# A change to a kernel

A Trainium2 kernel in raw Bass. Each change is traced through the code before it is run; then its result is given, and at the end why.

## The inputs

From the reference program:

~~~python
kernel_name = 'mk_cond_seq_d4_seqx_r8_4a6dd3'
~~~

The reference program's inputs, by name, type and shape:

~~~text
x: float32 [32, 32, 144]
cond_1152: float32 [32, 144]
L0_cond_qkv_w: float32 [144, 432]
L0_cond_qkv_b: float32 [432]
L0_cond_proj_w: float32 [144, 144]
L0_cond_proj_b: float32 [144]
L0_cond_fc1_w: float32 [144, 576]
L0_cond_fc1_b: float32 [576]
L0_cond_fc2_w: float32 [576, 144]
L0_cond_fc2_b: float32 [144]
L0_cond_ada_w: float32 [144, 864]
L0_cond_ada_b: float32 [864]
L1_cond_w_qkv: float32 [144, 432]
L1_cond_b_qkv: float32 [432]
L1_cond_w_proj: float32 [144, 144]
L1_cond_b_proj: float32 [144]
L1_cond_qn_g: float32 [9]
L1_cond_qn_b: float32 [9]
L1_cond_kn_g: float32 [9]
L1_cond_kn_b: float32 [9]
L1_cond_w1: float32 [144, 576]
L1_cond_b1: float32 [576]
L1_cond_w2: float32 [576, 144]
L1_cond_b2: float32 [144]
L1_cond_w_ada: float32 [144, 864]
L1_cond_b_ada: float32 [864]
L2_cond_P: float32 [144, 64]
L2_cond_W: float32 [2016, 144]
L2_cond_b: float32 [2016]
L3_cond_W_qkv: float32 [144, 432]
L3_cond_b_qkv: float32 [432]
L3_cond_W_proj: float32 [144, 144]
L3_cond_b_proj: float32 [144]
L3_cond_W_fc1: float32 [144, 576]
L3_cond_b_fc1: float32 [576]
L3_cond_W_fc2: float32 [576, 144]
L3_cond_b_fc2: float32 [144]
L3_cond_W_ada: float32 [144, 864]
L3_cond_b_ada: float32 [864]
~~~

## The kernel

This version passes the check below. Parts that the changes do not touch are left out, as marked.

~~~python
from contextlib import ExitStack
from math import factorial
import numpy as np
import concourse.bass as bass
from concourse import mybir
F32 = mybir.dt.float32
ALU = mybir.AluOpType
ACT = mybir.ActivationFunctionType
AX = mybir.AxisListType
P = 128
SEQ, TOK, D = 32, 32, 144
T = SEQ * TOK // P
B = P // TOK
C = D // 2
HEADS, DH = 16, 9
HC = HEADS // 2
QKV = 3 * D
VW = DH + 1
G4 = 4
MLP = 4 * D
MC = 5
HT = T // 2
HTOK = HT * P
R = 64
PAIRS = SEQ // 2
SQUARINGS = 5
# ... lines 27 to 34 stand in the diff
    with ExitStack() as ctx:
        def sb(name, shape):
            return ctx.enter_context(nc.sbuf_tensor(name, shape, F32))
        def sem(name):
            return ctx.enter_context(nc.semaphore(name))
        ps = ctx.enter_context(nc.psum_tensor("ps", [P, 8, 512], F32))
        x = sb("x", [P, T, D])
        xn = sb("xn", [P, T, D])
        xmT = sb("xmT", [P, 2, T * P])
        qkv = sb("qkv", [P, T, QKV])
# ... lines 45 to 47 left out
        vexp = sb("vexp", [P, SEQ, 4, G4 * VW])
        probs = sb("probs", [P, 2, HEADS * TOK])
        probsT = sb("probsT", [P, 2, HEADS * TOK])
        rowmax = sb("rowmax", [P, 2, HEADS])
        rinv = sb("rinv", [P, 2, HEADS])
# ... lines 53 to 55 left out
        hT = sb("hT", [P, MC, T * P])
        gates = sb("gates", [P, NB, T, 2, D])
# ... lines 58 to 62 left out
        qk_sum = sb("qk_sum", [P, 4 * 2 * HEADS])
        qk_mean = sb("qk_mean", [P, 4 * 2 * HEADS])
        qk_rs = sb("qk_rs", [P, 4 * 2 * HEADS])
# ... lines 66 to 69 left out
        ident = sb("ident", [P, P])
# ... lines 71 to 85 left out
        dg = sb("dg", [R, 4])
# ... lines 87 to 89 left out
        UT = sb("UT", [R, D])
        U = sb("U", [C, 2, 2, R])
        sgn = sb("sgn", [P, R])
        EG = sb("EG", [P, 2, PAIRS, R])
        A, A2 = EG[:, 0], EG[:, 1]
        A3 = sb("A3", [P, PAIRS, R])
        EF = sb("EF", [P, 2, PAIRS, R])
        pol = EF[:, 1]
        kexp_flat = kexp[:].rearrange("p a c b h k -> p (a c b h k)")
        rotw = kexp_flat[0:C + 1].rearrange("p (c n) -> p c n", c=2)
        NP = HEADS * HEADS * DH
        prod_qk = kexp_flat[:, 0:NP]
        prod_pv = kexp_flat[:, NP:2 * NP]
# ... lines 103 to 115 stand in the diff
        ld_ada = [sem(f"ld_ada{n}") for n in range(NB)]
        ld_rot, ld_v, st_v = sem("ld_rot"), sem("ld_v"), sem("st_v")
        ld_id, pads_set = sem("ld_id"), sem("pads_set")
        ld_wq = [sem(f"ld_wq{n}") for n in range(NB)]
        ld_w = [sem(f"ld_w{n}") for n in range(NB)]
        silu_done, ones_set, ada_ps, ada_sb = sem("silu_done"), sem("ones_set"), sem("ada_ps"), sem("ada_sb")
        gseq_ps, gseq_sb, gate_ps, gate_sb = sem("gseq_ps"), sem("gseq_sb"), sem("gate_ps"), sem("gate_sb")
        v_ps, v_sb = sem("v_ps"), sem("v_sb")
        dve = sem("dve")
        act_own = sem("act_own")
        pool_own = sem("pool_own")
        gram_ps, w_ready, bc_ps, m_ready = sem("gram_ps"), sem("w_ready"), sem("bc_ps"), sem("m_ready")
        lit_in, lit_ps, lit_sb, ut_ps, ut_ready, u_ps, u_sb = (
            sem(s) for s in ("lit_in", "lit_ps", "lit_sb", "ut_ps", "ut_ready", "u_ps", "u_sb"))
        diag_ready, isd_ready = sem("diag_ready"), sem("isd_ready")
        a_ready, ex_ps, ex_act, ex_dve = sem("a_ready"), sem("ex_ps"), sem("ex_act"), sem("ex_dve")
        stats_ready, rstd_ready, xn_ready = sem("stats_ready"), sem("rstd_ready"), sem("xn_ready")
        xnT_ps, mod_done = sem("xnT_ps"), sem("mod_done")
        qkv_ps, qkv_sb = sem("qkv_ps"), sem("qkv_sb")
        qk_xc, qk_sq, qk_ss, qk_rstd, qk_norm = (sem(s) for s in ("qk_xc", "qk_sq", "qk_ss", "qk_rstd", "qk_norm"))
        v_spread = sem("v_spread")
        qkT_ps, q_sb, k_sb, k_act, k_dve = sem("qkT_ps"), sem("q_sb"), sem("k_sb"), sem("k_act"), sem("k_dve")
# ... lines 138 to 143 stand in the diff
        xT_ps, xT_sb, z_ps, z_sb, y_ps, y_sb, d_ps, x_rot = (
            sem(s) for s in ("xT_ps", "xT_sb", "z_ps", "z_sb", "y_ps", "y_sb", "d_ps", "x_rot"))
        stored = sem("stored")
        LNS = 2 * NB
        ATT = T + 4
        FC2_BANK = (6, 3)
        SPREAD_BANK = (2, 3, 4)
        O_BANK = (2, 3, 3)
        EX0, EX1 = (3, 4), (5, 6)
# ... lines 153 to 202 left out
        def _(pe):
# ... lines 204 to 234 left out
            def chain(steps):
                first, chain_at[0] = chain_at[0], min(chain_at[0] + steps, CHAIN)
                for j in range(first, chain_at[0]):
                    chain_step(j)
            def modulation(n):
# ... lines 240 to 243 left out
                for i, kind in enumerate((0, 1, 3, 4)):
                    for c in range(2):
                        col = kind * D + c * C
                        mm = chunked(ps[0:C, 6, (2 * i + c) * SEQ:(2 * i + c + 1) * SEQ],
                                     lambda kc, k: w[0:k, kc, col:col + C], lambda kc, k: sT[0:k, kc, :],
                                     padded=False)
                mm.then_inc(ada_ps, 1)
                if n >= 1:
                    pe.wait_ge(gseq_sb, n)
                for i, kind in enumerate((2, 5)):
                    mm = chunked(ps[0:SEQ, 5, i * D:(i + 1) * D], lambda kc, k: sT[0:k, kc, :],
                                 lambda kc, k: w[0:k, kc, kind * D:(kind + 1) * D], padded=False)
                mm.then_inc(gseq_ps, 1)
            def spread_gates(i):
                pe.wait_ge(gseq_sb, i // T + 1)
                if i >= 3:
# ... lines 260 to 266 stand in the diff
                    for kc in range(2):
                        k = C + 1 - kc
                        for q in range(B):
                            col = (r * B + q) * 512
                            mm = pe.matmul(ps[32 * q:32 * q + 32, r, :], sT[0:k, kc, :], rotw[0:k, kc, col:col + 512],
                                           start=kc == 0, stop=kc == 1)
                    mm.then_inc(v_ps, 1)
            def pair_products(banks, lhs, rhs, every):
                for first in range(2):
                    for i in range(8):
                        for p in range(2):
                            m = (first ^ p) * 8 + i
                            row = slice(R * p, R * p + R)
                            mm = pe.matmul(ps[row, banks[m // 8], (m % 8) * R:(m % 8 + 1) * R],
                                           lhs(row, m), rhs(row, m), start=True, stop=True)
                        if (first * 8 + i + 1) % every == 0 and (first, i) != (1, 7):
                            chain(1)
                mm.then_inc(ex_ps, 1)
                chain(1)
            def mat(buf):
                return lambda row, m: buf[row, m, :]
            def half_of(buf, i):
                return lambda row, m: buf[row, i, m, :]
            def expm(e):
                if e == 0:
                    pe.wait_ge(gate_sb, NB * T)
# ... lines 293 to 317 stand in the diff
            def ln_transpose(i, h):
                pe.wait_ge(xn_ready, 2 * i + h + 1)
                if i >= 1:
                    pe.wait_ge(mod_done, 2 * i + h - 1)
                if i == 1:
                    pe.wait_ge(ex_act, 2 + SQUARINGS)
                    pe.wait_ge(sub_done, T)
                for t in range(HT * h, HT * h + HT):
                    for c in range(2):
                        mm = pe.transpose(ps[0:C, 2 * h + c, (t % HT) * P:(t % HT + 1) * P],
# ... lines 328 to 362 stand in the diff
                if n == 0:
                    chain(CH_START)
# ... lines 365 to 370 left out
                for t in range(T):
# ... lines 372 to 374 left out
                    if t >= 3:
                        pe.wait_ge(qkv_sb, T * n + t - 2)
                    elif n >= 1:
                        pe.wait_ge(gelu_done, 2 * MC * n)
                        pe.wait_ge(gated2, T * n)
                        if n == 2:
                            pe.wait_ge(x_rot, T)
                    elif t == 1:
# ... lines 383 to 400 stand in the diff
                    if t < 2:
                        pe.wait_ge(v_sb, 2)
                    else:
                        pe.wait_ge(sub_done, t - 1)
                    for d in range(DH):
# ... lines 406 to 413 stand in the diff
                    if n == 1:
                        pe.wait_ge(qk_norm, p // 2 + 1)
                    if p >= 1:
                        pe.wait_ge(k_sb, 4 * na + p)
                    for i in range(2):
                        for c in range(2):
                            for j in range(2):
                                mm = pe.transpose(ps[0:C, 4 + i, (2 * c + j) * P:(2 * c + j + 1) * P],
                                                  qkv[:, 2 * p + j, i * D + c * C:i * D + (c + 1) * C], ident[:, :])
                    mm.then_inc(qkT_ps, 1)
# ... lines 424 to 457 left out
                def o_transpose(t):
# ... lines 459 to 464 left out
                    for c in range(2):
                        mm = pe.transpose(ps[0:C, O_BANK[n], c * P:(c + 1) * P], o[:, t % 2, c * C:(c + 1) * C], ident[:, :])
                    mm.then_inc(oT_ps, 1)
# ... lines 468 to 473 left out
                for st in range(0 if n else ATT):
                    if 0 <= st - 4 < T:
# ... lines 476 to 487 stand in the diff
                        ln_transpose(2 * n + 1, 0)
                if n:
                    qk_transpose(0)
                for st in range(ATT if n else 0):
                    if 0 <= st - 4 < T:
                        project(st - 4)
                    if st < T and st % 2 == 0 and st // 2 + 1 < T // 2:
# ... lines 495 to 508 stand in the diff
                    pe.wait_ge(mod_done, 4 * n + 2 + h + 1)
                    for m in range(MC):
                        i = MC * h + m
                        if i == 3:
                            ln_transpose(2 * n + 1, 1)
                        if i >= 2:
                            pe.wait_ge(gelu_done, 2 * MC * n + i - 1)
                        rows = min(P, MLP - P * m)
                        chunked(ps[0:rows, 4 + i % 2, :], lambda kc, k: w1[0:k, s, kc, m * P:m * P + rows],
                                lambda kc, k: xmT[0:k, kc, HTOK * h:HTOK * (h + 1)]).then_inc(h_ps, 1)
# ... lines 519 to 537 left out
        def _(v):
            own = [0]
            def link(ins):
                own[0] += 1
                ins.then_inc(dve, 1)
                v.wait_ge(dve, own[0])
# ... lines 544 to 601 left out
            def chain(steps):
                first, chain_at[0] = chain_at[0], min(chain_at[0] + steps, CHAIN)
                for j in range(first, chain_at[0]):
                    chain_step(j)
# ... lines 606 to 616 left out
            def expm(e):
                if e == 1:
                    v.wait_ge(ex_act, 1)
                    link(v.tensor_scalar(pol, A2, cf[8], None, ALU.mult))
                    link(v.scalar_tensor_tensor(out=pol, in0=A, scalar=cf[7], in1=pol, op0=ALU.mult, op1=ALU.add))
                    add_eye(pol, cf[6]).then_inc(ex_dve, 1)
                elif e == 2:
                    link(v.tensor_scalar(EF[:, 0], A2, cf[5], None, ALU.mult))
                    link(v.scalar_tensor_tensor(out=EF[:, 0], in0=A, scalar=cf[4], in1=EF[:, 0], op0=ALU.mult, op1=ALU.add))
                    link(add_eye(EF[:, 0], cf[3]))
                    v.wait_ge(ex_ps, 3)
                    v.scalar_tensor_tensor(out=halves(pol), in0=pair_banks(EX0), scalar=-1.0, in1=halves(EF[:, 0]),
                                           op0=ALU.mult, op1=ALU.add).then_inc(ex_dve, 1)
                elif e == 3:
                    v.wait_ge(ex_dve, 2)
                    link(v.scalar_tensor_tensor(out=EF[:, 0], in0=A2, scalar=cf[2], in1=A, op0=ALU.mult, op1=ALU.add))
                    link(add_eye(EF[:, 0], 1.0))
                    v.wait_ge(ex_ps, 4)
                    v.scalar_tensor_tensor(out=halves(EF[:, 0]), in0=pair_banks(EX1), scalar=-1.0, in1=halves(EF[:, 0]),
                                           op0=ALU.mult, op1=ALU.add).then_inc(ex_dve, 1)
                elif e == EXPM - 1:
                    v.wait_ge(ex_ps, 5 + 2 * SQUARINGS - 1)
                    link(v.tensor_copy(halves(A3[:]), pair_banks(EX0)))
                    add_eye(A3, -1.0).then_inc(ex_dve, 1)
            def ln_stats(i, h):
# ... lines 642 to 648 stand in the diff
                    v.wait_ge(x_mid, T * (i // 2) + HT * (h + 1))
                for t in range(HT * h, HT * h + HT):
                    ins = v.bn_stats(bn[:, t, :], x[:, t, :])
                link(ins)
                for t in range(HT * h, HT * h + HT):
                    ins = v.bn_aggr(mv[:, t, :], bn[:, t, :])
                ins.then_inc(stats_ready, 1)
            def ln_apply(i, h):
# ... lines 657 to 659 left out
                for t in range(HT * h, HT * h + HT):
                    ins = v.tensor_scalar(xn[:, t, :], x[:, t, :], mv[:, t, 0:1], rstd[:, t:t + 1],
                                          ALU.subtract, ALU.mult)
                ins.then_inc(xn_ready, 1)
            def modulate(i, h):
# ... lines 665 to 671 left out
                shift = mod[:, n, k, :, b0:b0 + HT * B].unsqueeze(3).to_broadcast([C, 2, HT * B, TOK])
                link(v.tensor_tensor(dst, ps[0:C, 2 * h:2 * h + 2, :].rearrange("p c (b t) -> p c b t", t=TOK),
                                     scale, ALU.mult))
                v.tensor_tensor(dst, dst, shift, ALU.add).then_inc(mod_done, 1)
            for n in range(NB):
                if n == 0:
                    v.wait_ge(gram_ps, 1)
                    v.tensor_copy(W[:], ps[0:R, 7, 0:R]).then_inc(w_ready, 1)
                    v.wait_ge(ld_id, 32)
# ... lines 681 to 686 stand in the diff
                if n != 1:
                    ln_stats(2 * n, 0)
# ... lines 689 to 695 left out
                if n == 0:
                    chain(CH_QKV * HT)
                    v.wait_ge(ld_const, 16 * 4)
                    v.tensor_scalar(kscale[:], kmask[:], gb[:, 2:3], None, ALU.mult)
# ... lines 700 to 728 stand in the diff
                    if na or p >= 2:
                        v.wait_ge(s_ps, T * n + 2 * p - 2)
                    for j in range(K_ACT, HC):
                        dst = kexp[0:C, p % 2, :, :, j, :]
                        src = kT[:].rearrange("p (c b t) -> p c b t", c=2, t=TOK)
                        if n == 1:
                            ins = v.tensor_scalar(dst, src, kscale[:, j:j + 1], kbias[:, j:j + 1], ALU.mult, ALU.add)
# ... lines 736 to 741 stand in the diff
                def shift_scores(t):
                    v.wait_ge(s_ps, T * n + t + 1)
                    s = by_head(ps[:, t % 2, :])
                    v.tensor_reduce(rowmax[:, t % 2, :], s, AX.X, ALU.max).then_inc(max_done, 1)
                    v.wait_ge(max_done, T * n + t + 1)
                    if na >= 0 and (na or t >= 2):
                        v.wait_ge(pT_ps, T * na + t - 1)
                    v.tensor_tensor(by_head(probs[:, t % 2, :]), s,
                                    rowmax[:, t % 2, :].unsqueeze(2).to_broadcast([P, HEADS, keys]),
                                    ALU.subtract).then_inc(sub_done, 1)
                def normalise(t):
                    v.wait_ge(o_ps, T * na + t + 1)
                    acc = ps[:, 6, 0:HEADS * VW].rearrange("p (h d) -> p h d", h=HEADS)
                    link(v.reciprocal(rinv[:, t % 2, :], acc[:, :, DH]))
                    if n or t >= 2:
                        v.wait_ge(oT_ps, T * n + t - 1)
# ... lines 758 to 782 stand in the diff
                    v.wait_ge(pr_ps, T * n + t + 1)
                    if n == 0 and t == 0:
                        v.wait_ge(gate_sb, T * NB)
                    if t >= 4:
                        v.wait_ge(x_mid, T * n + t - 3)
                    elif n:
                        v.wait_ge(x_end, T * n)
                    v.tensor_tensor(delta[:, t % 4, :], ps[:, O_BANK[n], 0:D], gates[:, n, t, 0, :],
                                    ALU.mult).then_inc(gated1, 1)
                def gate2(t):
# ... lines 793 to 797 left out
                    v.tensor_tensor(delta[:, t % 4, :], ps[:, FC2_BANK[t % 2], 0:D], gates[:, n, t, 1, :],
                                    ALU.mult).then_inc(gated2, 1)
# ... lines 800 to 804 left out
                    if st == ATT - 1:
                        modulate(2 * n + 1, 0)
# ... lines 807 to 838 stand in the diff
                ln_apply(2 * n + 1, 1)
                modulate(2 * n + 1, 1)
                chain(MC)
                for t in range(T):
                    gate2(t)
                    chain(1)
# ... lines 845 to 851 left out
        def _(a):
# ... lines 853 to 861 left out
            a.dma_start(wq[0:C + 1, 1], qkv_w[1]).then_inc(ld_wq[1], 16)
            for w, src in ((wp[0:C + 1], proj_w), (w1[0:C + 1], fc1_w), (w2, fc2_w)):
# ... lines 864 to 872 stand in the diff
            def halves(buf):
                return buf.rearrange("p (a m) r -> p a m r", a=2)
            def expm(e):
                if e == 0:
                    a.wait_ge(ex_ps, 1)
                    a.mul(halves(A2), pair_banks(EX0), -1.0).then_inc(ex_act, 1)
                elif e == 1:
                    a.wait_ge(ex_ps, 2)
                    a.copy(halves(A3[:]), pair_banks(EX1)).then_inc(ex_act, 1)
                elif e == 4:
                    a.wait_ge(ex_ps, 5)
                    a.copy(halves(EF[:, 1]), pair_banks(EX0)).then_inc(ex_act, 1)
                elif 5 <= e < EXPM - 1:
                    i = e - 5
                    dst = EG if i % 2 == 0 else EF
                    a.wait_ge(ex_ps, 5 + 2 * i + 1)
                    a.copy(halves(dst[:, 0]), pair_banks(EX0))
                    a.wait_ge(ex_ps, 5 + 2 * i + 2)
                    a.copy(halves(dst[:, 1]), pair_banks(EX1)).then_inc(ex_act, 1)
            for n in range(NB):
# ... lines 893 to 907 stand in the diff
                    a.activation(qk_mean[:], qk_sum[:], ACT.Sqrt, bias=qk_eps[:, 0:1], scale=1.0 / DH).then_inc(qk_rstd, 1)
                for t in range(T):
# ... lines 910 to 912 left out
                    a.copy(qkv[:, t, :], ps[:, 4 + t % 3, 0:QKV]).then_inc(qkv_sb, 1)
                    if n == 1 and t % HT == HT - 1:
                        h = t // HT
                        a.wait_ge(qk_xc, h + 1)
                        a.wait_ge(xnT_ps, 4 * n + 2)
                        a.activation(xn[:].rearrange("p a b -> p (a b)").rearrange("p (t g) -> p t g", t=HT),
# ... lines 919 to 937 stand in the diff
                        a.wait_ge(qkT_ps, 4 * na + p + 1)
# ... lines 939 to 942 left out
                        else:
                            a.copy(dst, src).then_inc(q_sb, 1)
# ... lines 945 to 951 left out
                    for j in (range(0, 1) if part == 0 else range(1, K_ACT)):
# ... lines 953 to 956 left out
                        else:
                            ins = a.activation(dst, src, ACT.Copy, scale=kmask[:, j:j + 1])
                    if part == 1:
                        ins.then_inc(k_act, 1)
                def exponential(t):
                    a.wait_ge(sub_done, T * n + t + 1)
                    p = probs[:, t % 2, 0:HEADS * (TOK if n else HEADS)]
                    a.activation(p, p, ACT.Exp, scale=DH ** -0.5).then_inc(exp_done, 1)
                def probs_out(t):
# ... lines 966 to 968 left out
                    a.copy(probsT[:, t % 2, :], ps[:, 2, :]).then_inc(pT_sb, 1)
                def o_out(t):
                    a.wait_ge(oT_ps, T * n + t + 1)
                    if n or t >= 2:
                        a.wait_ge(pr_ps, T * n + t - 1)
# ... lines 974 to 985 stand in the diff
                    if st // 2 + 1 < T // 2:
# ... lines 987 to 989 left out
                    if st < T:
                        exponential(st)
# ... lines 992 to 1002 left out
        def _(g):
            own = [0]
            def link(ins):
                own[0] += 1
                ins.then_inc(pool_own, 1)
                g.wait_ge(pool_own, own[0])
            for w in (wq, wp, w1):
                ins = g.memset(w[64:P], 0.0)
# ... lines 1011 to 1014 left out
            def add_delta(n, t, gated, done):
                g.wait_ge(gated, T * n + t + 1)
                g.tensor_tensor(x[:, t, :], x[:, t, :], delta[:, t % 4, :], ALU.add).then_inc(done, 1)
            def ln_rstd(i, h):
                t = slice(HT * h, HT * h + HT)
                g.wait_ge(stats_ready, 2 * i + h + 1)
                link(g.tensor_scalar(veps[:, t], mv[:, t, 1], EPS, None, ALU.add))
                g.tensor_tensor(rstd[:, t], veps[:, t], half_neg[:].to_broadcast([P, HT]), ALU.pow).then_inc(rstd_ready, 1)
            for n in range(NB):
                if n != 1:
# ... lines 1025 to 1036 stand in the diff
                            g.wait_ge(s_ps, t - 1)
                        q_, k_ = (qkv[:, t, i * D:(i + 1) * D].rearrange("p (h d) -> p d h", h=HEADS) for i in range(2))
                        g.tensor_tensor(prod_slot[t % 2].rearrange("p (d h k) -> p d h k", d=DH, h=HEADS),
# ... lines 1040 to 1053 stand in the diff
                        g.wait_ge(o_ps, T)
                    for b in range(B):
                        for q in range(G4):
                            src = qkv[TOK * b:TOK * b + TOK, HT * h:HT * h + HT, 2 * D:].rearrange(
                                "p t (g s d) -> p t g s d", g=4, s=G4)[:, :, :, q, :]
                            dst = vexp[TOK * q:TOK * q + TOK].rearrange(
                                "p (t b) g (s d) -> p t b g s d", b=B, s=G4)[:, HT * h:HT * h + HT, b, :, q, 0:DH]
                            link(g.tensor_copy(dst, src))
                    g.sem_inc(v_spread, 1)
                for t in range(0 if n else 2, T):
# ... lines 1064 to 1070 stand in the diff
                        ln_rstd(2, 0)
def with_bias_row(w, b):
# ... lines 1073 to 1123 left out
~~~

## The check

Each version is built for the chip and then run in the instruction-level simulator with its race detector on. The run must end, and the outputs must be finite and agree with the reference within bounds. A version can fail by a data race, a semaphore race, a deadlock, NaN or inf, wrong values, a read of memory that it has not written, or a refusal by the build. The simulator fills memory that was never written with NaN and refuses most reads of bytes that still belong to an earlier tile. The race detector takes semaphore waits and drains, with what follows from them, as order. Queue order serves between TensorE's matmuls and transposes, except in the row-tile case below; on another engine it does not order a compute instruction's write after an earlier compute instruction's read, whatever the distance. It also counts as data races, when nothing orders them, two engines on one PSUM bank and 32-partition quadrant, reads included; two matmuls from different row tiles of one tiling mode into one bank and quadrant; and two Pool instructions in which different Q7 cores both read or both write the same 16 partitions, the cores being counted from each operand's start partition. A wait on an engine's compute instruction covers its earlier compute instructions. Most reads of SBUF or PSUM bytes last written under another tensor's name are refused, padding included.

## Change 1, to the kernel above

~~~diff
--- before.py
+++ after.py
@@ -27,8 +27,7 @@
 EPS, QK_EPS = 1e-6, 1e-5
 NB = 3
 CHAIN = 2 * R + 3
-CH_START, CH_QKV, CH_SPREAD, CH_SUM, CH_EXPM = 3, 2, 12, 4, 4
-ISD_TILE = (R - CH_START - CH_QKV * 4 - CH_SPREAD) // (CH_SUM + CH_EXPM) + 1
+CH_START, CH_QKV, CH_SUM, CH_EXPM, CH_L1 = 5, 2, 2, 2, 3
 EXPM = 5 + SQUARINGS
 def fused_blocks(nc, x_in, cond_t, ada_w, qkv_w, proj_w, fc1_w, fc2_w, qk_gb, rot_w, p_in, pt_in,
                  eye, head_mask, below, seq_mask, skew, out):
@@ -103,13 +102,11 @@
         o_heads = kexp_flat[:, 2 * NP:2 * NP + 2 * D].rearrange("p (i f) -> p i f", i=2)
         vsb = vexp[:].rearrange("p a b c -> p (a b c)")[:, 0:1024].rearrange("p (r n) -> p r n", r=2)
         spread_seq = vexp[:].rearrange("p a b c -> p (a b c)")[0:SEQ, 1024:1024 + T * P]
-        gsb = vexp[:].rearrange("p a b c -> p (a b c)")[0:SEQ, 2048:2048 + 4 * D].rearrange("p (l n) -> p l n", l=2)
+        gsb = vexp[:].rearrange("p a b c -> p (a b c)")[0:SEQ, 2048:2048 + 6 * D].rearrange("p (l n) -> p l n", l=NB)
         prod_slot = [prod_qk, hT[:].rearrange("p a b -> p (a b)")[:, 0:NP]]
         adaw = hT[:].rearrange("p a b -> p (a b)")[0:C + 1, 0:2 * 2 * 6 * D].rearrange(
             "p (l c n) -> p l c n", l=2, c=2)
-        xn_flat = xn[:].rearrange("p a b -> p (a b)")
-        xn_z = xn_flat[:, 0:HTOK]
-        xn_y = xn_flat[:, HTOK:2 * HTOK]
+        z_rot, y_rot = probs, probsT
         o_dram = nc.dram_tensor("o_scratch", (SEQ, HEADS, TOK, DH), F32, kind="Internal").ap()
         v_dram = nc.dram_tensor("v_scratch", (R, SEQ, R), F32, kind="Internal").ap()
         ld_const, ld_cond, ld_x, ld_p = sem("ld_const"), sem("ld_cond"), sem("ld_x"), sem("ld_p")
@@ -138,6 +135,7 @@
         s_ps, max_done, sub_done, exp_done = sem("s_ps"), sem("max_done"), sem("sub_done"), sem("exp_done")
         pT_ps, pT_sb, o_ps, o_sb = sem("pT_ps"), sem("pT_sb"), sem("o_ps"), sem("o_sb")
         oT_ps, oT_sb, pr_ps, gated1, x_mid = sem("oT_ps"), sem("oT_sb"), sem("pr_ps"), sem("gated1"), sem("x_mid")
+        pv_prod = sem("pv_prod")
         qk_prod, heads_out, o_stored = sem("qk_prod"), sem("heads_out"), sem("o_stored")
         o_back = [sem("o_back0"), sem("o_back1")]
         h_ps, gelu_done, m_ps, gated2, x_end = sem("h_ps"), sem("gelu_done"), sem("m_ps"), sem("gated2"), sem("x_end")
@@ -260,7 +258,7 @@
                     pe.wait_ge(gate_sb, i - 2)
                 t = i % T
                 pe.matmul(ps[:, SPREAD_BANK[i % 3], 0:2 * D], spread_seq[:, t * P:(t + 1) * P],
-                          gsb[:, i // T % 2, :], start=True, stop=True).then_inc(gate_ps, 1)
+                          gsb[:, i // T, :], start=True, stop=True).then_inc(gate_ps, 1)
             def rotation_generators():
                 pe.wait_ge(ld_rot, 16)
                 for r in range(2):
@@ -293,25 +291,25 @@
                     pe.wait_ge(gseq_sb, NB)
                     pe.wait_ge(ada_sb, NB)
                     pe.wait_ge(a_ready, 1)
-                    pair_products(EX0, mat(A), mat(A), 4)
+                    pair_products(EX0, mat(A), mat(A), 8)
                 elif e == 1:
                     pe.wait_ge(ex_act, 1)
-                    pair_products(EX1, mat(A2), mat(A), 4)
+                    pair_products(EX1, mat(A2), mat(A), 8)
                 elif e == 2:
                     pe.wait_ge(ex_act, 2)
                     pe.wait_ge(ex_dve, 1)
-                    pair_products(EX0, mat(A3), mat(pol), 4)
+                    pair_products(EX0, mat(A3), mat(pol), 8)
                 elif e == 3:
                     pe.wait_ge(ex_dve, 2)
-                    pair_products(EX1, mat(A3), mat(pol), 4)
+                    pair_products(EX1, mat(A3), mat(pol), 8)
                 elif e == 4:
                     pe.wait_ge(ex_dve, 3)
-                    pair_products(EX0, half_of(EF, 0), lambda row, m: ident[row, row], 4)
+                    pair_products(EX0, half_of(EF, 0), lambda row, m: ident[row, row], 8)
                 else:
                     i = e - 5
                     src = EF if i % 2 == 0 else EG
                     pe.wait_ge(ex_act, 3 + i)
-                    every = 8 if i < SQUARINGS - 1 else 4
+                    every = 16 if i < SQUARINGS - 1 else 8
                     pair_products(EX0, half_of(src, 1), half_of(src, 0), every)
                     if i < SQUARINGS - 1:
                         pair_products(EX1, half_of(src, 0), half_of(src, 1), every)
@@ -328,35 +326,37 @@
                                           xn[:, t, c * C:(c + 1) * C], ident[:, :])
                 mm.then_inc(xnT_ps, 1)
             def rotate():
+                for h in range(2):
+                    pe.wait_ge(x_end, T + HT * (h + 1))
+                    for t in range(HT * h, HT * h + HT):
+                        for c in range(2):
+                            mm = pe.transpose(ps[0:C, 2 * h + c, (t % HT) * P:(t % HT + 1) * P], x[:, t, c * C:(c + 1) * C],
+                                              ident[:, :])
+                    mm.then_inc(xT_ps, 1)
+                chain(CHAIN)
                 pe.wait_ge(u_sb, 1)
                 for h in range(2):
-                    pe.wait_ge(x_end, T * 2)
-                    if h == 1:
-                        pe.wait_ge(xT_sb, 1)
-                    for t in range(HT * h, HT * h + HT):
-                        for c in range(2):
-                            mm = pe.transpose(ps[0:C, c, (t % HT) * P:(t % HT + 1) * P], x[:, t, c * C:(c + 1) * C],
-                                              ident[:, :])
-                    mm.then_inc(xT_ps, 1)
                     pe.wait_ge(xT_sb, h + 1)
                     for c in range(2):
-                        mm = pe.matmul(ps[:, 2, :], U[:, c].rearrange("p i r -> p (i r)"),
+                        mm = pe.matmul(ps[:, 4 + h, :], U[:, c].rearrange("p i r -> p (i r)"),
                                        xmT[0:C, c, HTOK * h:HTOK * (h + 1)], start=c == 0, stop=c == 1)
                     mm.then_inc(z_ps, 1)
+                for h in range(2):
                     pe.wait_ge(z_sb, h + 1)
                     for i in range(HT * B // 2):
                         for p in range(2):
                             b = HT * B * h + 2 * i + p
                             row = slice(R * p, R * p + R)
-                            mm = pe.matmul(ps[0:R, 4 + p, i * TOK:(i + 1) * TOK], A3[row, b // 2, :],
-                                           xn_z[row, (b % (HT * B)) * TOK:(b % (HT * B) + 1) * TOK],
+                            mm = pe.matmul(ps[0:R, 2 * h + p, i * TOK:(i + 1) * TOK], A3[row, b // 2, :],
+                                           z_rot[row, h, (b % (HT * B)) * TOK:(b % (HT * B) + 1) * TOK],
                                            start=True, stop=True)
                     mm.then_inc(y_ps, 1)
+                for h in range(2):
                     pe.wait_ge(y_sb, h + 1)
                     for t in range(HT * h, HT * h + HT):
                         if t >= 2:
                             pe.wait_ge(x_rot, t - 1)
-                        pe.matmul(ps[:, 6 + t % 2, 0:D], xn_y[0:R, (t % HT) * P:(t % HT + 1) * P], UT[:, :],
+                        pe.matmul(ps[:, 6 + t % 2, 0:D], y_rot[0:R, h, (t % HT) * P:(t % HT + 1) * P], UT[:, :],
                                   start=True, stop=True).then_inc(d_ps, 1)
             for n in range(NB):
                 s = n % 2
@@ -383,18 +383,14 @@
                         pe.wait_ge(gseq_sb, 1)
                     chunked(ps[:, 4 + t % 3, 0:QKV], lambda kc, k: xmT[0:k, kc, t * P:(t + 1) * P],
                             lambda kc, k: wq[0:k, s, kc, :]).then_inc(qkv_ps, 1)
-                    if t >= HT:
-                        chain(CH_QKV if n == 0 else 1)
+                    if n == 0 and t >= HT:
+                        chain(CH_QKV)
                 if n == 0:
                     pe.wait_ge(ld_const, 16 * 4)
                     pe.wait_ge(qkv_sb, T)
                     modulation(1)
                     rotation_generators()
                     modulation(2)
-                    for i in range(NB * T):
-                        spread_gates(i)
-                        if i % 2:
-                            chain(CH_SPREAD * 2 // (NB * T))
                 na = n - 1
                 def sum_products(t):
                     pe.wait_ge(qk_prod, t + 1)
@@ -406,8 +402,8 @@
                         mm = pe.matmul(ps[:, t % 2, 0:HEADS * HEADS], ident[:, :],
                                        prod_slot[t % 2][:, d * HEADS * HEADS:(d + 1) * HEADS * HEADS],
                                        start=d == 0, stop=d == DH - 1)
-                        if d % 2 == 1:
-                            chain(CH_SUM // 4)
+                        if d % 4 == 3:
+                            chain(CH_SUM // 2)
                     mm.then_inc(s_ps, 1)
                 def qk_transpose(p):
                     pe.wait_ge(qkv_sb, T * n + (T if p == 0 else 2 * p + 2))
@@ -476,12 +472,17 @@
                         project(st - 4)
                     if st < T:
                         sum_products(st)
-                    elif st < EXPM:
+                    else:
                         chain(CH_SUM)
-                    if st < EXPM:
-                        expm(st)
+                    if st == 0:
+                        for i in range(NB * T):
+                            spread_gates(i)
+                            if i % (NB * T // CH_EXPM) == 5:
+                                chain(1)
+                    elif st <= EXPM:
+                        expm(st - 1)
                     else:
-                        chain(2)
+                        chain(CH_EXPM)
                     if 0 <= st - 3 < T:
                         o_transpose(st - 3)
                     if st == ATT - 2:
@@ -495,14 +496,14 @@
                         qk_transpose(st // 2 + 1)
                     if st < T:
                         scores(st)
-                    chain(1)
+                    chain(CH_L1 // 2)
                     if 0 <= st - 1 < T:
                         probs_transpose(st - 1)
                     if 0 <= st - 2 < T:
                         values(st - 2)
                     if 0 <= st - 3 < T:
                         o_transpose(st - 3)
-                    chain(1)
+                    chain((CH_L1 + 1) // 2)
                     if st == ATT - 2:
                         ln_transpose(2 * n + 1, 0)
                 def fc1(h):
@@ -642,7 +643,7 @@
                 if i == 0:
                     v.wait_ge(ld_x, 16)
                 elif i == 4:
-                    v.wait_ge(x_rot, T)
+                    v.wait_ge(x_rot, HT * (h + 1))
                 elif i % 2 == 0:
                     v.wait_ge(x_end, x_updates(i // 2) - HT * (1 - h))
                 else:
@@ -681,6 +682,7 @@
                     chain(CH_START)
                     modulation(0)
                 if n == 2:
+                    chain(CHAIN)
                     for t in range(T):
                         v.wait_ge(d_ps, t + 1)
                         v.tensor_tensor(x[:, t, :], x[:, t, :], ps[:, 6 + t % 2, 0:D], ALU.add).then_inc(x_rot, 1)
@@ -700,29 +702,6 @@
                     v.tensor_scalar(kbias[:], kmask[:], gb[:, 3:4], None, ALU.mult)
                     modulation(1)
                     modulation(2)
-                    chain(CH_SPREAD)
-                    v.wait_ge(ld_v, 32)
-                    v.tensor_tensor(A, A2, sgn[:].unsqueeze(1).to_broadcast([P, PAIRS, R]), ALU.mult).then_inc(a_ready, 1)
-                    v.wait_ge(a_ready, 1)
-                if n == 1:
-                    for h in range(2):
-                        qk = qkv[:, HT * h:HT * h + HT, 0:2 * D].rearrange("p t (g d) -> p t g d", d=DH)
-                        def by_head(stat):
-                            return stat[:].rearrange("p (t g) -> p t g", t=HT)
-                        def over_head(stat):
-                            return by_head(stat).unsqueeze(3).to_broadcast([P, HT, 2 * HEADS, DH])
-                        v.wait_ge(qkv_sb, T * n + HT * (h + 1))
-                        link(v.tensor_reduce(by_head(qk_sum), qk, AX.X, ALU.add))
-                        link(v.tensor_scalar(qk_mean[:], qk_sum[:], 1.0 / DH, None, ALU.mult))
-                        v.tensor_tensor(qk, qk, over_head(qk_mean), ALU.subtract).then_inc(qk_xc, 1)
-                        v.wait_ge(qk_sq, h + 1)
-                        v.tensor_reduce(by_head(qk_sum), xn[:].rearrange("p a (g d) -> p (a g) d", d=DH).rearrange(
-                            "p (t g) d -> p t g d", t=HT), AX.X, ALU.add).then_inc(qk_ss, 1)
-                        v.wait_ge(qk_rstd, h + 1)
-                        link(v.reciprocal(qk_rs[:], qk_mean[:]))
-                        v.tensor_tensor(qk, qk, over_head(qk_rs), ALU.mult).then_inc(qk_norm, 1)
-                        if h == 0:
-                            chain(HT)
                 na = n - 1
                 def spread_keys(p):
                     v.wait_ge(k_sb, 4 * na + p + 1)
@@ -736,6 +715,25 @@
                         else:
                             ins = v.tensor_scalar(dst, src, kmask[:, j:j + 1], None, ALU.mult)
                     ins.then_inc(k_dve, 1)
+                if n == 1:
+                    for h in range(2):
+                        qk = qkv[:, HT * h:HT * h + HT, 0:2 * D].rearrange("p t (g d) -> p t g d", d=DH)
+                        def by_head(stat):
+                            return stat[:].rearrange("p (t g) -> p t g", t=HT)
+                        def over_head(stat):
+                            return by_head(stat).unsqueeze(3).to_broadcast([P, HT, 2 * HEADS, DH])
+                        v.wait_ge(qkv_sb, T * n + HT * (h + 1))
+                        link(v.tensor_reduce(by_head(qk_sum), qk, AX.X, ALU.add))
+                        link(v.tensor_scalar(qk_mean[:], qk_sum[:], 1.0 / DH, None, ALU.mult))
+                        v.tensor_tensor(qk, qk, over_head(qk_mean), ALU.subtract).then_inc(qk_xc, 1)
+                        if h == 1:
+                            spread_keys(0)
+                        v.wait_ge(qk_sq, h + 1)
+                        v.tensor_reduce(by_head(qk_sum), xn[:].rearrange("p a (g d) -> p (a g) d", d=DH).rearrange(
+                            "p (t g) d -> p t g d", t=HT), AX.X, ALU.add).then_inc(qk_ss, 1)
+                        v.wait_ge(qk_rstd, h + 1)
+                        link(v.reciprocal(qk_rs[:], qk_mean[:]))
+                        v.tensor_tensor(qk, qk, over_head(qk_rs), ALU.mult).then_inc(qk_norm, 1)
                 keys = TOK if n else HEADS
                 def by_head(buf):
                     return buf[:, 0:HEADS * keys].rearrange("p (h k) -> p h k", h=HEADS)
@@ -758,25 +756,19 @@
                     v.tensor_tensor(o[:, t % 2, :].rearrange("p (h d) -> p h d", h=HEADS), acc[:, :, 0:DH],
                                     rinv[:, t % 2, :].unsqueeze(2).to_broadcast([P, HEADS, DH]),
                                     ALU.mult).then_inc(o_sb, 1)
+                def sum_probs(t):
+                    v.wait_ge(exp_done, t + 1)
+                    link(v.tensor_reduce(rowmax[:, t % 2, :], by_head(probs[:, t % 2, :]), AX.X, ALU.add))
+                    link(v.reciprocal(rinv[:, t % 2, :], rowmax[:, t % 2, :]))
                 def weigh_heads(t):
-                    pr = by_head(probs[:, t % 2, :])
-                    values = qkv[:, t, 2 * D:].rearrange("p (k d) -> p d k", k=HEADS)
-                    v.wait_ge(exp_done, t + 1)
-                    link(v.tensor_reduce(rowmax[:, t % 2, :], pr, AX.X, ALU.add))
-                    link(v.reciprocal(rinv[:, t % 2, :], rowmax[:, t % 2, :]))
                     prod = prod_pv.rearrange("p (h d k) -> p h d k", h=HEADS, d=DH)
                     if t >= 2:
                         v.wait_ge(o_stored, 16 * B * (t - 1))
+                    v.wait_ge(pv_prod, t + 1)
                     dst = o_heads[:, t % 2].rearrange("p (h d) -> p h d", h=HEADS)
-                    for g in range(4):
-                        hs = slice(4 * g, 4 * g + 4)
-                        if g == 2 and t + 1 < T:
-                            shift_scores(t + 1)
-                        link(v.tensor_tensor(prod[:, hs], pr[:, hs].unsqueeze(2).to_broadcast([P, 4, DH, HEADS]),
-                                             values.unsqueeze(1).to_broadcast([P, 4, DH, HEADS]), ALU.mult))
-                        chain(1)
+                    for hs in (slice(0, HC), slice(HC, HEADS)):
                         link(v.tensor_reduce(dst[:, hs], prod[:, hs], AX.X, ALU.add))
-                        chain(1)
+                        chain(CH_EXPM // 2)
                     v.tensor_tensor(dst, dst, rinv[:, t % 2, :].unsqueeze(2).to_broadcast([P, HEADS, DH]),
                                     ALU.mult).then_inc(heads_out, 1)
                 def gate1(t):
@@ -807,32 +799,35 @@
                 for st in range(0 if n else ATT):
                     if 0 <= st - 4 < T:
                         gate1(st - 4)
+                    if 1 <= st <= T:
+                        sum_probs(st - 1)
+                    chain(CH_SUM)
+                    if st < T:
+                        shift_scores(st)
+                    if 1 <= st <= T:
+                        weigh_heads(st - 1)
+                    else:
+                        chain(CH_EXPM)
                     if st == 0:
-                        chain(CH_SUM)
-                        shift_scores(0)
-                        chain(CH_EXPM)
-                    elif st <= T:
-                        weigh_heads(st - 1)
-                    elif st < EXPM:
-                        chain(CH_SUM + CH_EXPM)
-                    else:
-                        chain(2)
-                    if st < EXPM:
-                        expm(st)
+                        v.wait_ge(ld_v, 32)
+                        v.tensor_tensor(A, A2, sgn[:].unsqueeze(1).to_broadcast([P, PAIRS, R]), ALU.mult).then_inc(a_ready, 1)
+                        v.wait_ge(a_ready, 1)
+                    elif st <= EXPM:
+                        expm(st - 1)
                     mlp_norm(st)
-                if n:
+                if n == 2:
                     spread_keys(0)
                 for st in range(ATT if n else 0):
                     if 0 <= st - 4 < T:
                         gate1(st - 4)
                     if st < T:
                         shift_scores(st)
-                    chain(1)
+                    chain(CH_L1 // 2)
                     if st < T and st % 2 == 0 and st // 2 + 1 < T // 2:
                         spread_keys(st // 2 + 1)
                     if 0 <= st - 2 < T:
                         normalise(st - 2)
-                    chain(1)
+                    chain((CH_L1 + 1) // 2)
                     mlp_norm(st)
                 ln_stats(2 * n + 1, 1)
                 chain(2)
@@ -864,9 +859,7 @@
                 a.dma_start(w[:, 1], src[1]).then_inc(ld_w[1], 16)
             def gates_by_sequence(n):
                 a.wait_ge(gseq_ps, n + 1)
-                if n == 2:
-                    a.wait_ge(gate_ps, T)
-                a.copy(gsb[:, n % 2, :], ps[0:SEQ, 5, 0:2 * D]).then_inc(gseq_sb, 1)
+                a.copy(gsb[:, n, :], ps[0:SEQ, 5, 0:2 * D]).then_inc(gseq_sb, 1)
             gates_by_sequence(0)
             def pair_banks(banks):
                 return ps[:, banks[0]:banks[1] + 1, :].rearrange("p a (m r) -> p a m r", r=R)
@@ -893,15 +886,15 @@
                 if n == 2:
                     for h in range(2):
                         a.wait_ge(xT_ps, h + 1)
-                        a.copy(xmT[0:C, :, HTOK * h:HTOK * (h + 1)], ps[0:C, 0:2, :]).then_inc(xT_sb, 1)
+                        a.copy(xmT[0:C, :, HTOK * h:HTOK * (h + 1)], ps[0:C, 2 * h:2 * h + 2, :]).then_inc(xT_sb, 1)
+                    for h in range(2):
                         a.wait_ge(z_ps, h + 1)
-                        a.copy(xn_z, ps[:, 2, :]).then_inc(z_sb, 1)
+                        a.copy(z_rot[:, h, :], ps[:, 4 + h, :]).then_inc(z_sb, 1)
+                    for h in range(2):
                         a.wait_ge(y_ps, h + 1)
-                        if h == 1:
-                            a.wait_ge(d_ps, HT)
-                        ydst = xn_y[0:R].rearrange("p (i q t) -> p i q t", q=2, t=TOK)
+                        ydst = y_rot[0:R, h, :].rearrange("p (i q t) -> p i q t", q=2, t=TOK)
                         for p in range(2):
-                            ins = a.copy(ydst[:, :, p, :], ps[0:R, 4 + p, 0:HTOK // 2].rearrange("p (i t) -> p i t", t=TOK))
+                            ins = a.copy(ydst[:, :, p, :], ps[0:R, 2 * h + p, 0:HTOK // 2].rearrange("p (i t) -> p i t", t=TOK))
                         ins.then_inc(y_sb, 1)
                 def deviation(h):
                     a.wait_ge(qk_ss, h + 1)
@@ -919,19 +912,12 @@
                                      qkv[:, HT * h:HT * h + HT, 0:2 * D], ACT.Square).then_inc(qk_sq, 1)
                     if n == 1 and t == HT + 1:
                         deviation(0)
-                if n == 1:
-                    deviation(1)
                 if n == 0:
                     gates_by_sequence(1)
                     for r in range(2):
                         a.wait_ge(v_ps, r + 1)
                         a.copy(vsb[:, r, :], ps[:, r, :]).then_inc(v_sb, 1)
-                    for i in range(NB * T):
-                        if i == T:
-                            gates_by_sequence(2)
-                        a.wait_ge(gate_ps, i + 1)
-                        a.copy(gates[:, i // T, i % T].rearrange("p g f -> p (g f)"),
-                               ps[:, SPREAD_BANK[i % 3], 0:2 * D]).then_inc(gate_sb, 1)
+                    gates_by_sequence(2)
                 na = n - 1
                 def spread(p, part):
                     if part == 0:
@@ -974,12 +960,21 @@
                     a.copy(oT[0:C, t % 2], ps[0:C, O_BANK[n], 0:2 * P].rearrange("p (c t) -> p c t", c=2)).then_inc(oT_sb, 1)
                 if n:
                     spread(0, 0)
+                    if n == 1:
+                        deviation(1)
                     spread(0, 1)
                 for st in range(0 if n else ATT):
-                    if st < T:
+                    if st == 0:
+                        for i in range(NB * T):
+                            a.wait_ge(gate_ps, i + 1)
+                            a.copy(gates[:, i // T, i % T].rearrange("p g f -> p (g f)"),
+                                   ps[:, SPREAD_BANK[i % 3], 0:2 * D]).then_inc(gate_sb, 1)
+                            if i == 5:
+                                exponential(0)
+                    elif st < T:
                         exponential(st)
-                    if st < EXPM:
-                        expm(st)
+                    if 1 <= st <= EXPM:
+                        expm(st - 1)
                     if 0 <= st - 3 < T:
                         o_out(st - 3)
                 for st in range(ATT if n else 0):
@@ -1025,12 +1020,19 @@
                     ln_rstd(2 * n, 0)
                 ln_rstd(2 * n, 1)
                 if n == 0:
+                    def weigh_values(t):
+                        g.wait_ge(exp_done, t + 1)
+                        if t:
+                            g.wait_ge(heads_out, t)
+                        pr = probs[:, t % 2, 0:HEADS * HEADS].rearrange("p (h k) -> p h k", h=HEADS)
+                        values = qkv[:, t, 2 * D:].rearrange("p (k d) -> p d k", k=HEADS)
+                        g.tensor_tensor(prod_pv.rearrange("p (h d k) -> p h d k", h=HEADS, d=DH),
+                                        pr.unsqueeze(2).to_broadcast([P, HEADS, DH, HEADS]),
+                                        values.unsqueeze(1).to_broadcast([P, HEADS, DH, HEADS]),
+                                        ALU.mult).then_inc(pv_prod, 1)
                     g.wait_ge(v_ps, 2)
                     for t in range(T):
                         g.wait_ge(qkv_sb, t + 1)
-                        if t == ISD_TILE:
-                            g.wait_ge(diag_ready, 1)
-                            g.tensor_tensor(dg[:, 1:2], dg[:, 0:1], dg[:, 2:3], ALU.pow).then_inc(isd_ready, 1)
                         if t == 1:
                             g.wait_ge(gseq_ps, NB)
                         if t >= 2:
@@ -1040,14 +1042,11 @@
                                         q_.unsqueeze(3).to_broadcast([P, DH, HEADS, HEADS]),
                                         k_.unsqueeze(2).to_broadcast([P, DH, HEADS, HEADS]),
                                         ALU.mult).then_inc(qk_prod, 1)
+                        if t >= 1:
+                            weigh_values(t - 1)
                         if t >= 6:
                             add_delta(n, t - 6, gated1, x_mid)
-                    g.wait_ge(st_v, 16 * 2 * B)
-                    g.wait_ge(gate_ps, T * NB)
-                    link(g.memset(vexp[:], 0.0))
-                    for q in range(B):
-                        link(g.memset(vexp[32 * q:32 * q + 32].rearrange("p s g (h d) -> p (s g) h d", h=G4)[:, :, q, DH:VW], 1.0))
-                    link(g.memset(hT[R:P, MC - 1, :], 1.0))
+                    weigh_values(T - 1)
                 for h in range(2 if n else 0):
                     g.wait_ge(qkv_sb, T * n + HT * (h + 1))
                     if n == 2:
@@ -1064,7 +1063,18 @@
                     add_delta(n, t, gated1, x_mid)
                     if t == HT:
                         ln_rstd(2 * n + 1, 0)
+                        if n == 0:
+                            g.wait_ge(st_v, 16 * 2 * B)
+                            g.wait_ge(gate_ps, T * NB)
+                            link(g.memset(vexp[:], 0.0))
+                            for q in range(B):
+                                link(g.memset(vexp[32 * q:32 * q + 32].rearrange(
+                                    "p s g (h d) -> p (s g) h d", h=G4)[:, :, q, DH:VW], 1.0))
+                            link(g.memset(hT[R:P, MC - 1, :], 1.0))
                 ln_rstd(2 * n + 1, 1)
+                if n == 0:
+                    g.wait_ge(diag_ready, 1)
+                    g.tensor_tensor(dg[:, 1:2], dg[:, 0:1], dg[:, 2:3], ALU.pow).then_inc(isd_ready, 1)
                 for t in range(T):
                     add_delta(n, t, gated2, x_end)
                     if n == 0 and t == HT:
~~~

### Trace

1. Hunks in order.
- Constants: CH_START 5, CH_QKV 2, CH_SUM 2, CH_EXPM 2, CH_L1 3; ISD_TILE goes.
- `gsb` gets three slots. `z_rot, y_rot = probs, probsT` replace views of `xn`. New semaphore `pv_prod`.
- TensorE: `spread_gates` moves into st 0; expm runs at st-1 with coarser `every`. `rotate` is re-banked (0-3, 4-5, 2h+p) and runs `chain(CHAIN)` inside. CH_L1 is used in blocks 1 and 2.
- VectorE: `ln_stats(4,h)` waits per half. `chain(CHAIN)` enters at n==2. `spread_keys(0)` moves into the n==1 norm. `sum_probs` splits off and the product leaves.
- ScalarE: gate copies go to st 0, rotation copies are rebanked, `deviation(1)` moves.
- Pool: `weigh_values` added; the memsets and the `dg` power move later.

2. Do the two chain counts match? T=8, HT=4, ATT=12, EXPM=10, CHAIN=131. TensorE in block 0: 5, then 4 tiles × 2 = 8, giving 13. `sum_products` chains at d=3 and 7, so 2; st 8-11 call `chain(2)`. At st 0, `i % 12 == 5` hits i=5 and 17, so 2. With every=8, `pair_products` chains once inside and once at its end, 2. The squarings i<4 use every=16, whose only hit is the excluded (1,7), so 1+1. The last has every=8, so 2. St 11 takes 2. Each st is 4: 13+48=61. VectorE: 5+8, then `chain(CH_SUM)` plus 2 per st, again 61. They agree.

3. Can a chain step wait on something its partner reaches only later? At st, VectorE runs `sum_probs(st-1)`, chain 2, `shift_scores(st)`, `weigh_heads(st-1)` with 2 steps, `expm(st-1)`. TensorE runs the 2 steps inside `sum_products(st)`, then `s_ps`, then the 2 steps in expm. `shift_scores` needs `s_ps` after the first two on both sides. At st 0 the step at i=17 comes after `gate_sb` 15; ScalarE stops at i=5 for `exponential(0)`, whose `sub_done` 1 needs only `s_ps` 1, already issued. No cycle.

4. Does Pool's new work close a loop? For t=3: qk product waits `s_ps` 2; then `weigh_values(2)` waits `exp_done` 3 and `heads_out` 2, given by `weigh_heads(1)` at st 2. `weigh_heads(2)` at st 3 waits `pv_prod` 3. Last: `weigh_values(7)` wants `exp_done` 8 and `heads_out` 7, before `add_delta(2)`. `gate1(5)` at st 9 wants only `x_mid` 2, given at t=7. It runs on.

5. Memory of the split product. `prod_pv` is one buffer: Pool rewrites it after `heads_out` t, whose instruction follows both reduces. `probs[t%2]` is rewritten by `shift_scores(t+2)`; `weigh_heads(t)` at st t+1 has already waited `pv_prod` t+1. `rowmax` and `rinv` slots are rewritten behind linked waits and `exp_done`. The region shared with `rotw` is freed by `g.wait_ge(v_ps, 2)`. All operands are SBUF, so Pool may take them.

6. The power step: Pool waits `diag_ready` only after `ln_rstd(1,1)`, which needs `ln_stats(1,1)`. If VectorE wanted `isd_ready` within its first 61 steps, this would hang. `chain_step` is left out; the removed ISD_TILE formula counts toward R=64, placing it near step 64. `chain(2)` and `chain(MC)` follow `ln_stats(1,1)`, so steps 61-67 come after it. Pool is then at that wait.

7. Moved memsets: does fc2 of block 0 see `hT[R:P, MC-1, :]` as ones? They now follow `ln_rstd(1,0)`, so the first half's norm does not cover them. In `fc1(0)`, however, `if i == 3: ln_transpose(2 * n + 1, 1)` waits `xn_ready` 4, which needs `rstd_ready` from `ln_rstd(1,1)`, after the linked memsets. The `vexp` fill waits `st_v` and `gate_ps` 24; its next writers come later in Pool and are linked. `gsb` ends at 2048+864=2912 of 5120 and overlaps neither `vsb` nor `spread_seq`.

8. Spread and expm banks. Spread uses 2, 3, 4 after `qkv_sb` T; expm(0) waits `gate_sb` 24 before banks 3, 4. `gseq_sb` and `ada_sb` free banks 5, 6. The last expm now runs at st 10, with VectorE reading banks 3, 4. `ln_transpose(1,0)` touches 0, 1. `fc1(0)` into bank 4 waits `mod_done` 3, issued by VectorE at st 11, after that copy. `ln_transpose(1,1)` into bank 3 waits `xn_ready` 4, later still.

9. Block 1: does `spread_keys(0)` inside h==1 deadlock? It waits `k_sb` 1. ScalarE has passed `qk_xc` 2, then runs `spread(0, 0)` on `qkT_ps` 1. TensorE's `qk_transpose(0)` needs `qkv_sb` 16 and `qk_norm` 1, both already given. Then VectorE gives `qk_ss` 2, which `deviation(1)` takes. Tiles 0 and 1 belong to the normalised half. The order resolves.

10. Chain in block 1: 61+2+5+8=76 on VectorE (TensorE's MLP chain lines are left out). Twelve st at 1+2 give 112, the MLP 127, and `chain(CHAIN)` the last four on both engines. TensorE reaches it after `x_end` 16, which needs `gate2`; VectorE has issued all of those by then. No printed ScalarE line takes part.

11. Rotation banks and aliases. Transposes for h=0 write 0, 1 after `x_end` 12; h=1 writes 2, 3 after 16, past `gate2`'s reads of bank 3. z fills 4, 5, whose gelu reads precede the `xT_sb` copies on ScalarE. y writes banks 2h+p: the two row tiles p take separate banks, and `z_sb` 1 already follows both xT copies. d uses 6, 7, with `x_rot` t-1 guarding reuse. `probs` [P,2,512] exactly fits HTOK=512. ScalarE writes it after `z_ps`, behind TensorE's block-1 reads. Block 2's `shift_scores` waits `s_ps` 17, issued after the y matmuls. `probsT` is read by d and rewritten only after a later `pT_ps`.

12. `ln_stats(4,h)` waiting `x_rot` 4 then 8: one engine increments in order, so tiles 0-3 are covered. `xn` no longer holds z or y.

13. Nothing found breaks order or values. The riskiest access is VectorE overwriting `probs` while Pool may still read; `v.wait_ge(pv_prod, t + 1)` closes it. What remains open is the unseen chain step near 64 and its tail. The forecast is a pass.

Verdict before the run: it passes the check (chance of passing: 82 in 100).

### Result

The version passed the check.

## Why change 1 passed

A near version deadlocked:

~~~text
DeadlockException: Deadlock detected!
simulate(): machine quiescent with 27 timeline(s) still parked — deadlock:
  core 0 I-147: parked on SemWait { wait: SyncWait { sync_type: semaphore, id: 189, ant_name: Some("x_end"), wait_mode: sem_ge_imm, wait_value: Some(20), wait_reg: None }, receive_overhead_ns: 0 }
  core 0 I-1882: parked on SemWait { wait: SyncWait { sync_type: semaphore, id: 141, ant_name: Some("u_sb"), wait_mode: sem_ge_imm, wait_value: Some(1), wait_reg: None }, receive_overhead_ns: 12 }
[cut]
~~~

From that version to this one:

~~~diff
--- before.py
+++ after.py
@@ -28,5 +28,5 @@
 NB = 3
 CHAIN = 2 * R + 3
-CH_START, CH_QKV, CH_SUM, CH_EXPM, CH_L1 = 5, 2, 2, 2, 2
+CH_START, CH_QKV, CH_SUM, CH_EXPM, CH_L1 = 5, 2, 2, 2, 3
 EXPM = 5 + SQUARINGS
 def fused_blocks(nc, x_in, cond_t, ada_w, qkv_w, proj_w, fc1_w, fc2_w, qk_gb, rot_w, p_in, pt_in,
@@ -334,4 +334,5 @@
                                               ident[:, :])
                     mm.then_inc(xT_ps, 1)
+                chain(CHAIN)
                 pe.wait_ge(u_sb, 1)
                 for h in range(2):
@@ -682,4 +683,5 @@
                     modulation(0)
                 if n == 2:
+                    chain(CHAIN)
                     for t in range(T):
                         v.wait_ge(d_ps, t + 1)
~~~

The change could most easily have broken on the length of the shared chain. `CHAIN = 2 * R + 3` is 131, and `chain` clips at that value but runs only the steps it is given.

On VectorE, block 0 gives 5 + 8 + 12·4 = 61, and its MLP part gives 2 + 5 + 8, reaching 76. In the near version `CH_L1` is 2, so `CH_L1 // 2` and `(CH_L1 + 1) // 2` give 1 + 1. Twelve trips then reach 100 and the MLP 115, sixteen short. No `chain(CHAIN)` stood before the rotation, so the result behind `u_sb` was never made (the steps that make it are in the left-out `chain_step`; that the repair only adds steps and passes shows the link).

The message fits: one instruction is parked on `u_sb` at 1, likely TensorE's `pe.wait_ge(u_sb, 1)` in `rotate`. Another is parked on `x_end` at 20, likely a wait on block 2, since `x_end` is 16 after block 1.

With `CH_L1` at 3 the trips give 1 + 2 and VectorE reaches 127. By this count the value 3 alone would still leave four steps (not run). `chain(CHAIN)` on both engines finishes them: on TensorE before `pe.wait_ge(u_sb, 1)`, on VectorE before `v.wait_ge(d_ps, t + 1)`. The rule, that a wait needs its producer's steps to be issued, comes from the code.

On a chip. No chip run of this version is shown, and a pass in the simulator leaves that open.

The trace in hindsight. Step 10 decided it: 76, 112, 127, then `chain(CHAIN)` for the last four, which recounts correctly. Step 13 nevertheless named `probs` against Pool as the riskiest access, while the near run broke on the chain's length.

Step 4 is false in "wants only `x_mid` 2": `gate1(5)` also waits for `pr_ps` 6. The conclusion stands, since no printed line ties that wait to `add_delta(2)` or to what follows it on Pool.

Step 6 rested on the left-out `chain_step` and on the removed `ISD_TILE` formula for placing the power step near 64. Step 10 rested partly on TensorE's left-out MLP chain lines, and step 11 on left-out lines for the reuse of `probsT`. The pass settles in the simulator the doubt step 13 left open about the step near 64 and the chain's tail.

To carry over. When a change redistributes the steps of a sequence spread over loops on two engines, add the steps up on each engine to the consumer's wait and check that the remainder is issued before it.
